# A change to a kernel

A Trainium2 kernel in raw Bass. Each change is traced through the code before it is run; then its result is given, and at the end why.

## The inputs

From the reference program:

~~~python
kernel_name = 'mk_xattn_ffn_d1_seqx_r2_4f4bd9'
~~~

The reference program's inputs, by name, type and shape:

~~~text
x: float32 [8, 512, 2048]
ctx_4096: float32 [8, 512, 2048]
L0_ffn_A_w: float32 [512, 2048]
L0_ffn_B_w: float32 [2048, 512]
L0_ffn_Wq_w: float32 [16, 2048]
L0_ffn_keys: float32 [64, 16]
~~~

## The kernel

This version passes the check below. Parts that the changes do not touch are left out, as marked.

~~~python
from contextlib import ExitStack
import numpy as np
import concourse.bass as bass
from concourse import mybir
F32 = mybir.dt.float32
F32R = mybir.dt.float32r
ALU = mybir.AluOpType
ACT = mybir.ActivationFunctionType
B, L, D = 8, 512, 2048
P = 128
CH = 512
GPB = D // CH
GROUPS = B * GPB
LT = L // P
CT = CH // P
# ... lines 16 to 18 left out
NFFN, EXPERTS, RANK, RDIM, TOPE = 512, 64, 8, 16, 16
# ... lines 20 to 25 left out
RING = 4
ROWS = np.concatenate([np.arange(P), 511 - np.arange(P), 255 - np.arange(P), 256 + np.arange(P)])
LAST_ROW = P
def transform_tables():
    H = L // 2
    p = np.arange(P)
    cos, sin, pi = np.cos, np.sin, np.pi
    def alt(n):
        return 1.0 - 2.0 * (n % 2)
    cyc = [2 * p, 2 * p + 1]
    neg = [8 * p + 1, 8 * p + 5]
    fwd = []
    for par in range(2):
        th = 2 * pi * np.outer(p + 0.5, cyc[par]) / L
# ... lines 40 to 46 left out
    for par in range(2):
        near = 2 * pi * np.outer(p + 0.5, neg[par]) / (2 * L)
        far = 2 * pi * np.outer(255 - p + 0.5, neg[par]) / (2 * L)
# ... lines 50 to 54 left out
    for par in range(2):
# ... lines 56 to 58 left out
        if par == 0:
            even[0] = alt(np.arange(P + 1)) / L
            odd[0] = 0.0
            even -= even[:, P:]
# ... lines 63 to 93 stand in the diff
    neg_cos, neg_sin = ([both(fn, neg[par], 2 * L) for par in range(2)] for fn in (cos, sin))
    for half, n in enumerate((p, 255 - p)):
        cyc_cos[0][half][0] /= 2
# ... lines 97 to 107 left out
def build_program(nc, x, ctx, a_w, b_w, wq_w, keys, tables, out):
    with ExitStack() as st:
        place = [st]
        def sb(name, shape, dt=F32):
            return place[0].enter_context(nc.sbuf_tensor(name, shape, dt))
# ... lines 113 to 117 left out
        def sem(name):
            return st.enter_context(nc.semaphore(name))
# ... lines 120 to 126 left out
        xfs, v_cyc, v_neg = [None, None], [None, None], [None, None]
        xfs[0], half_fold, stat_in = sb("xf0", [P, 4, CH]), sb("half_fold", [P, 4, CH]), sb("stat_in", [P, LT, CH])
        xfs[1], vf = sb("xf1", [P, 4, CH]), sb("vf", [P, 4, CH])
        fwd, v_last = sb("fwd", [P, 13, P]), sb("v_last", [P, CH])
        v_cyc[0], v_neg[0] = sb("v_cyc0", [P, 6, CH]), sb("v_neg0", [P, 6, CH])
        p_f, lags = sb("p_f", [P, 4, CH]), sb("lags", [P, L])
# ... lines 133 to 140 stand in the diff
        ones, rstd, shift = sb("ones", [P, 2]), sb("rstd", [P, LT]), sb("shift", [P, LT])
        consts = sb("consts", [P, 1 + 2 * LT])
        top, exp_top = sb("top", [P, CT, 16]), sb("exp_top", [P, CT, TOPK])
        neg_max, exp_sum, inv_sum = sb("neg_max", [P, CT]), sb("exp_sum", [P, CT]), sb("inv_sum", [P, CT])
        evac_ps = [ps(f"evac{s}", [P, CH]) for s in range(2)]
        lag_ps = [ps(f"lag{s}", [P, L]) for s in range(2)]
        pair_ps = ps("pair", [P, 4, CH])
# ... lines 148 to 159 left out
        scores, rest = sb("scores", [P, EXPERTS]), sb("rest", [P, EXPERTS])
# ... lines 161 to 166 left out
        z_ps, sc_ps, zt_ps = ps("z", [P, NFFN]), ps("score_sums", [P, 512]), ps("zt", [P, KN, P])
        out_ps = [ps(f"out{n}", [P, 512]) for n in range(2)]
# ... lines 169 to 176 stand in the diff
        consts_set, squares_summed = sem("consts_set"), sem("squares_summed")
        x_loaded = [sem(f"x_loaded{n}") for n in range(2)]
        v_loaded, last_loaded, normed = sem("v_loaded"), sem("last_loaded"), sem("normed")
        v1_loaded = sem("v1_loaded")
# ... lines 181 to 191 stand in the diff
        small_loaded, xin_loaded, out_stored = sem("small_loaded"), sem("xin_loaded"), sem("out_stored")
        cin_loaded, c_added = sem("cin_loaded"), sem("c_added")
        part_loaded = [sem(f"part_loaded{n}") for n in range(PARTS)]
        part_hi, part_lo, pool_low = sem("part_hi"), sem("part_lo"), sem("pool_low")
# ... lines 196 to 215 left out
        def at_group(arr, k, r, off):
# ... lines 217 to 223 stand in the diff
            return isinstance(i, int) and i == n
# ... lines 225 to 228 left out
        def evac_wt(i, n):
            return 12 * i + 4 + n - (8 if is_step(i, GROUPS) else 0)
# ... lines 231 to 236 left out
        def prod_x(i, n):
            return n if is_step(i, 0) else 6 * i - 4 + n
        def prod_w(i, n):
# ... lines 240 to 252 stand in the diff
        NORM_STEPS = LT + 1
# ... lines 254 to 261 left out
        HALVES = (slice(0, D // 2), slice(D // 2, D))
# ... lines 263 to 290 left out
        def _(sp):
# ... lines 292 to 306 left out
            sp.dma_start(fwd[:].rearrange("p n m -> p (n m)"), tables["fwd"]).then_inc(fwd_loaded, 16)
            sp.dma_start(ones[:], tables["ones"]).then_inc(fwd_loaded, 16)
            load_last(-1, 1, 0)
            load_stat(-1, 0, stat_in[:], stat_loaded)
# ... lines 311 to 317 stand in the diff
                if is_step(i, 0):
                    sp.wait_ge(stat_used, LT * 2)
                    load_stat(-1, 1, stat_in[:], stat_loaded)
                if i + 2 < GROUPS:
# ... lines 322 to 328 stand in the diff
                    if not is_step(i, 1):
                        sp.wait_ge(evac_ready, evac_neg(i, 3) + 1)
# ... lines 331 to 422 left out
        def _(pe):
            def split_mm(out, lhs_hi, lhs_lo, rhs_hi, rhs_lo, start, stop):
                nc.tensor.matmul(out, lhs_hi, rhs_hi, start=start, stop=False)
                nc.tensor.matmul(out, lhs_hi, rhs_lo, start=False, stop=False)
                return nc.tensor.matmul(out, lhs_lo, rhs_hi, start=False, stop=stop)
# ... lines 428 to 456 left out
            def body(k, r, a, b, f, s):
# ... lines 458 to 468 left out
                def x_spectrum(n):
# ... lines 470 to 478 left out
                    for part, (t, fold) in enumerate(((4, 0), (1, 3)) if n == 0 else ((2, 2), (3, 1))):
                        last = nc.tensor.matmul(pair_ps[:, 2 * n + part, :], fwd[:, t, :], xfs[i % 2][:, fold, :], start=True, stop=True)
                    last.then_inc(pair_ready, 1)
                def ctx_negacyclic(blocks):
                    for n in blocks:
# ... lines 484 to 488 left out
                        first, second = (3, 1) if n % 2 == 0 else (0, 2)
                        nc.tensor.matmul(evac_ps[n % 2][:], fwd[:, t, :], v[:, first, :], start=True, stop=False)
# ... lines 491 to 503 stand in the diff
                def turn_weights():
                    if is_step(i, 1):
                        pe.wait_ge(tables_loaded, 16 * 4)
                    if is_step(i, GROUPS):
# ... lines 508 to 519 stand in the diff
                        for t in range(CT):
                            last = nc.tensor.transpose(turned(l)[:, t * P:(t + 1) * P], pick[:, t, l * P:(l + 1) * P], ident[:])
                        last.then_inc(evac_ready, 1)
# ... lines 523 to 540 left out
                def second_corr():
                    for t in (2, 3):
                        pe.wait_ge(corr_summed, corr_at(i, t - 2, 1))
                        for row in (0, 2, 3):
                            lag_share(t, row)
                        lag_share(t, 1).then_inc(lag_ready, 1)
                def weights_spectrum(n):
# ... lines 548 to 569 stand in the diff
                    return nc.tensor.matmul(pair_ps[:, bank, :], back[:, 3 * bank + n, :], r_f[:, row, :], start=n == 0, stop=n == 2)
# ... lines 571 to 589 left out
                if b:
                    for n in range(4):
# ... lines 592 to 607 stand in the diff
                        out_row(bank, 0)
                        out_row(bank, 1)
# ... lines 610 to 684 left out
        def _(dve):
            held = [0]
            def hold(sem_, value):
                dve.wait_ge(sem_, value)
                nc.vector.memset(pace[:, held[0] % 32:held[0] % 32 + 1], 0.0)
                held[0] += 1
            def statistics(src, q, n, tiles=range(LT)):
                for j in tiles:
                    op = nc.vector.bn_stats(bn_x[:, j, q, :], src[:, j, :])
                    if n is not None:
                        op.then_inc(stat_used, 1)
# ... lines 696 to 757 left out
            def tile_normalizer(t):
# ... lines 759 to 766 left out
                nc.vector.scalar_tensor_tensor(rstd2[:, col], root2, 1.5, near2, ALU.add, ALU.mult).then_inc(norm2_ready, 1)
                dve.wait_ge(norm2_ready, 2 * t + 1)
                nc.vector.scalar_tensor_tensor(shift2[:, col], mean2[:, 0:1], -1.0, rstd2[:, col],
                                               ALU.mult, ALU.mult).then_inc(norm2_ready, 1)
# ... lines 771 to 786 stand in the diff
                        if is_step(i, 0):
                            dve.wait_ge(fwd_loaded, 32)
# ... lines 789 to 791 left out
                def add_constant():
                    dve.wait_ge(dc_scaled, i + 1)
                    dve.wait_ge(prod_ready, prod_x(i, 0) + 1)
                    dc = v_cyc[cur][0:1, 0, :]
                    nc.vector.tensor_tensor(dc, dc, lag_ps[0][0:1, :], ALU.add).then_inc(dc_ready, 1)
                def cosine_sums(tiles):
                    for second in (0, 1):
                        for t in tiles:
                            cos_in = e[:, t, 0:2 * P].rearrange("p (s n) -> p s n", n=P)[:, :, 1:]
                            cos_ps, sin_ps = (lag_ps[t % 2][:, h * 2 * P:(h + 1) * 2 * P].rearrange("p (s n) -> p s n", n=P)[:, :, 1:]
                                              for h in range(2))
                            if not second:
                                dve.wait_ge(cos_copied, CT * i + t + 1)
                                op = nc.vector.tensor_tensor(cos_ps, cos_in, sin_ps, ALU.add)
                            else:
                                dve.wait_ge(lag_folded, corr_at(i, t, 0))
                                op = nc.vector.tensor_tensor(sin_ps, cos_in, sin_ps, ALU.subtract)
                            op.then_inc(lag_folded, 1)
                def half_sums(tiles, stages):
                    for second in stages:
                        for t in tiles:
                            high = lag_ps[t % 2][:].rearrange("p (h s n) -> p h s n", s=2, n=P)[:, :, 0, :]
                            low, total = (e[:, t, h * 2 * P:(h + 1) * 2 * P].rearrange("p (h n) -> p h n", n=P) for h in (1, 0))
                            if not second:
                                dve.wait_ge(low_copied, CT * i + t + 1)
                                op = nc.vector.tensor_tensor(total, high, low, ALU.add)
                            else:
                                dve.wait_ge(corr_summed, corr_at(i, t, 0))
                                op = nc.vector.tensor_tensor(low, high, low, ALU.subtract)
                            op.then_inc(corr_summed, 1)
                def sums_of(tiles):
                    cosine_sums(tiles)
                    half_sums(tiles, (0, 1))
                def topk(t, stage):
                    if stage == 0:
# ... lines 827 to 863 stand in the diff
                        statistics(stat_in, 2, 2, (1,))
                if is_step(i, 0):
                    dve.wait_ge(stat_loaded, 16)
                    statistics(stat_in, 0, 0)
                if a:
                    for n in range(2):
# ... lines 870 to 895 stand in the diff
                    dve.wait_ge(stat_loaded, 64)
                    statistics(r_f, 3, 3)
                woven = a and b and not is_step(i, 1)
# ... lines 899 to 906 stand in the diff
                if b:
                    for n in range(4):
                        blk = W_BLOCKS[n]
                        dve.wait_ge(pair_ready, pair_w(i, n) + 1)
                        if n == 0:
                            dve.wait_ge(minus_done, 4 * i)
                            dve.wait_ge(evac_act, 6 * i)
# ... lines 914 to 928 stand in the diff
                    tile_low(0, 1)
# ... lines 930 to 934 left out
                    half_statistics(1, 1, 1)
# ... lines 936 to 949 stand in the diff
                    dve.wait_ge(even_copied, i)
                    dve.wait_ge(pair_ready, pair_out(i, 1) + 1)
                    nc.vector.tensor_tensor(att_sb[:, 0:2, :], att_sb[:, 2:4, :], pair_ps[:, 2:4, :], ALU.add)
                    nc.vector.tensor_tensor(att_sb[:, 2:4, :], att_sb[:, 2:4, :], pair_ps[:, 2:4, :], ALU.subtract).then_inc(att_done, 1)
# ... lines 954 to 1053 left out
        def _(act):
# ... lines 1055 to 1098 left out
            def norm_tile(t, slot):
                act.wait_ge(norm2_ready, 2 * t + 2)
                col = bass.ds(t, 1)
                nc.scalar.activation(xn[:], rows[slot][:], ACT.Identity, bias=shift2[:, col],
                                     scale=rstd2[:, col]).then_inc(xn_ready, 1)
# ... lines 1104 to 1108 left out
            def body(k, r, a, b, f, s):
                i = 4 * k + 3 + r
                cur, before = (r + 1) % 2, r % 2
# ... lines 1112 to 1117 left out
                def copy_even():
# ... lines 1119 to 1121 left out
                    nc.scalar.activation(att_sb[:, 2:4, :], pair_ps[:, 0:2, :], ACT.Copy).then_inc(even_copied, 1)
                def weigh(g, t):
# ... lines 1124 to 1133 stand in the diff
                        nc.scalar.activation(e[:, t, 0:2 * P], lag_ps[t % 2][:, 0:2 * P], ACT.Copy).then_inc(cos_copied, 1)
                    for t in tiles:
                        act.wait_ge(lag_folded, corr_at(i, t, 1))
                        nc.scalar.activation(e[:, t, 2 * P:L].rearrange("p (h n) -> p h n", n=P),
# ... lines 1138 to 1147 stand in the diff
                    if b and not is_step(i, 1):
                        act.wait_ge(prod_ready, prod_w(i - 1, 3) + 1)
                    for part in range(2):
# ... lines 1151 to 1158 left out
                if a:
                    for part in range(2):
                        evac_from(part, evac_cyc(i, 2 + part), v_cyc[cur][:, 3 + part, :])
                    if is_step(i, 1):
                        last_exponentials()
                        evac_from(0, evac_neg(i, 0), v_neg[cur][:, 0, :])
                    for n in range(2):
                        minus(v_cyc[cur][:, 3 * n + 2, :], v_cyc[cur][:, 3 * n, :], 6 * i + 2 * n + 1)
# ... lines 1167 to 1182 stand in the diff
                    nc.scalar.activation(lag_ps[0][0:1, :], v_last[0:1, :], ACT.Copy, scale=float(L)).then_inc(dc_scaled, 1)
                    minus(v_neg[cur][:, 2, :], v_neg[cur][:, 0, :], 6 * i + 5)
# ... lines 1185 to 1193 stand in the diff
                    root(k + 2)
# ... lines 1195 to 1204 stand in the diff
                if i + 2 < GROUPS and r == 3:
                    norm_inputs(k, r, 2)
                    norm(k, r, 2, range(LT))
                if is_step(i, GROUPS):
# ... lines 1209 to 1212 left out
                    act.wait_ge(lag_ready, CT * GROUPS)
                    part_high(2)
                    act.wait_ge(prod_ready, prod_w(i, 1) + 1)
                    norm_tile(0, 0)
# ... lines 1217 to 1235 stand in the diff
                    for t in (2, 3):
                        top_exp(i, t)
# ... lines 1238 to 1244 stand in the diff
                    for q in range(3):
# ... lines 1246 to 1306 left out
        def _(pool):
# ... lines 1308 to 1318 left out
            def end_fold_x(g):
# ... lines 1320 to 1322 left out
                nc.gpsimd.tensor_tensor(xf[:, 2:4, :], half_fold[:, 0:4:2, :], half_fold[:, 1:4:2, :], ALU.subtract).then_inc(x_ready, 1)
            def begin_fold_v(g):
                pool.wait_ge(v_loaded, 16 * g)
                pool.wait_ge(x_ready, g + 1)
# ... lines 1327 to 1335 stand in the diff
                nc.gpsimd.tensor_tensor(dst, prod[:, slot, 0:2, :], prod[:, slot, 2:4, :], ALU.add).then_inc(add_done, 1)
            def fold_w(g, t):
                pool.wait_ge(weighted, CT * g + t + 1)
                lag = e[:, t, :].rearrange("p (s h n) -> p s h n", h=2, n=P)
                up, down = lag[:, :, 0, 1:], lag[:, :, 1, 1:]
# ... lines 1341 to 1351 stand in the diff
                done = 3 * (m - 2)
                pool.wait_ge(norm_step, NORM_STEPS * m + 1)
                nc.gpsimd.tensor_tensor(off, mean, near_mean[:], ALU.add).then_inc(var_step, 1)
# ... lines 1355 to 1360 left out
            def normalizers(m):
                mv, y = norm_x
                near, root = y[:, :, 0], y[:, :, 1]
# ... lines 1364 to 1390 left out
            first = prod[:, 1, :, :]
# ... lines 1392 to 1396 left out
            second = r_f[:, 4:8, :]
# ... lines 1398 to 1401 left out
            def body(k, r, a, b, f, s):
# ... lines 1403 to 1406 left out
                if f and b:
# ... lines 1408 to 1418 stand in the diff
                    add_half(1, 0, 1, 0)
                if a:
                    if not is_step(i, 0):
                        pool.wait_ge(lag_ready, CT * i)
# ... lines 1423 to 1438 left out
                if b:
                    if not is_step(i, 1):
                        pool.wait_ge(pair_ready, pair_out(i - 1, 1) + 1)
# ... lines 1442 to 1449 stand in the diff
                if is_step(i, GROUPS - 1):
                    add_half(0, 0, 0, 1)
                if is_step(i, GROUPS):
# ... lines 1453 to 1464 stand in the diff
                    for h in range(2):
# ... lines 1466 to 1488 left out
def kernel(**inputs):
# ... lines 1490 to 1495 left out
    for name in _INS:
        a = _np.ascontiguousarray(laid_out(name, _np.asarray(inputs[name])))
        arrays[f"in_{name}_dram"] = a
        args.append(nc.dram_tensor(f"in_{name}_dram", a.shape, _mybir.dt.from_np(a.dtype), kind="ExternalInput").ap())
# ... lines 1500 to 1506 left out
~~~

## The check

Each version is built for the chip and then run in the instruction-level simulator with its race detector on. The run must end, and the outputs must be finite and agree with the reference within bounds. A version can fail by a data race, a semaphore race, a deadlock, NaN or inf, wrong values, a read of memory that it has not written, or a refusal by the build. The simulator fills memory that was never written with NaN and refuses most reads of bytes that still belong to an earlier tile.

## Change 1, to the kernel above

~~~diff
--- before.py
+++ after.py
@@ -63,31 +63,29 @@
         evens.append(even)
         odds.append(odd)
     lags = [evens[0][:, :P], evens[1][:, :P], odds[1], odds[0][:, 1:P]]
-    near = [p, np.where(p == 0, P, H - p)]
     wts = []
     for par in range(2):
-        for fn in (cos, sin):
-            for half in range(2):
-                f = cyc[par].copy()
-                if par == 0:
-                    f[0] = H
-                m = fn(2 * pi * np.outer(near[half], f) / L)
-                if fn is cos:
-                    m -= 1.0
-                    if half == 0:
-                        m[0] = alt(f) - 1.0
-                elif half == 0:
-                    m[0] = 0.0
-                if par == 0 and fn is sin:
-                    m[:, 0] = 0.0
-                wts.append(m)
+        f = cyc[par].copy()
+        if par == 0:
+            f[0] = H
+        th = 2 * pi * np.outer(p, f) / L
+        c, s = cos(th), sin(th)
+        if par == 0:
+            c -= 1.0
+            c[0] = (cos(pi * f / 2) - 1.0) / 2
+            s[0] = 0.0
+            s[:, 0] = 0.0
+        else:
+            c[0] = 0.5
+            s[0] = sin(pi * f / 2) / 2
+        wts += [c, s]
     for par in range(2):
-        for fn in (cos, sin):
-            for half in range(2):
-                m = fn(2 * pi * np.outer(near[half], neg[par]) / (2 * L))
-                if half == 0 and fn is sin:
-                    m[0] = sin(pi * neg[par] / 2)
-                wts.append(m)
+        near, far = (2 * pi * np.outer(n, neg[par]) / (2 * L) for n in (p, H - p))
+        c, s = [cos(near), cos(far)], [sin(near) - 0.5, sin(far) - 0.5]
+        c_at, s_at = cos(pi * neg[par] / 4), sin(pi * neg[par] / 4)
+        c[0][0], c[1][0] = (c_at + 1.0) / 2, (c_at - 1.0) / 2
+        s[0][0], s[1][0] = s_at / 2 - 0.5, s_at / 2
+        wts += c + s
     def both(fn, f, length):
         return [2.0 * fn(2 * pi * np.outer(f, n + 0.5) / length) / (2 * L) for n in (p, 255 - p)]
     cyc_cos, cyc_sin = ([both(fn, cyc[par], L) for par in range(2)] for fn in (cos, sin))
@@ -133,8 +131,9 @@
         sb("apart", [P, CH])
         e, pick = sb("e", [P, CT, L]), sb("pick", [P, CT, L])
         v_neg[1], v_cyc[1] = sb("v_neg1", [P, 6, CH]), sb("v_cyc1", [P, 6, CH])
-        w_hi, w_lo = sb("w_hi", [P, LT, CH], F32R), sb("w_lo", [P, LT, CH], F32R)
-        wts_hi, wts_lo = sb("wts_hi", [P, 16, P], F32R), sb("wts_lo", [P, 16, P], F32R)
+        w_sb, w_cyc = sb("w_sb", [P, LT, CH]), sb("w_cyc", [P, 4, CH])
+        wts = sb("wts", [P, 12, P])
+        sb("apart2", [P, 20, P])
         prod = sb("prod", [P, 2, 4, CH])
         r_f, back = sb("r_f", [P, 8, CH]), sb("back", [P, 12, P])
         att_sb = sb("att_sb", [P, 4, CH])
@@ -169,8 +168,7 @@
         tp_ps.append(ps("tp2", [P, 4, P]))
         tp_ps.append(zt_ps)
         start_loaded = [sem(f"start_loaded{n}") for n in range(GPB)]
-        tables_loaded, fwd_loaded, tables_split, x0_half = (
-            sem("tables_loaded"), sem("fwd_loaded"), sem("tables_split"), sem("x0_half"))
+        tables_loaded, fwd_loaded, x0_half = sem("tables_loaded"), sem("fwd_loaded"), sem("x0_half")
         stat_loaded, stat_used = sem("stat_loaded"), sem("stat_used")
         stat_summed, near_done, var_step = sem("stat_summed"), sem("near_done"), sem("var_step")
         norm_step, root_done, norm_ready = sem("norm_step"), sem("root_done"), sem("norm_ready")
@@ -181,11 +179,12 @@
         x_half, x_ready, v_half, v_ready = sem("x_half"), sem("x_ready"), sem("v_half"), sem("v_ready")
         evac_ready, evac_act, evac_dve, minus_done = sem("evac_ready"), sem("evac_act"), sem("evac_dve"), sem("minus_done")
         dc_scaled, dc_ready, dc_put = sem("dc_scaled"), sem("dc_ready"), sem("dc_put")
-        w_hi_done, w_lo_done = sem("w_hi_done"), sem("w_lo_done")
+        w_copied, cyc_folded, edges_done = sem("w_copied"), sem("cyc_folded"), sem("edges_done")
         pair_ready, prod_ready, add_done = sem("pair_ready"), sem("prod_ready"), sem("add_done")
         lag_ready, cos_copied, lag_folded, low_copied, corr_summed = (
             sem("lag_ready"), sem("cos_copied"), sem("lag_folded"), sem("low_copied"), sem("corr_summed"))
-        topk_step, exp_done, inv_done, picked = sem("topk_step"), sem("exp_done"), sem("inv_done"), sem("picked")
+        topk_step = [sem(f"topk_step{t}") for t in range(CT)]
+        exp_done, inv_done, picked = sem("exp_done"), sem("inv_done"), sem("picked")
         weighted, w_folded, first_folded = sem("weighted"), sem("w_folded"), sem("first_folded")
         even_copied, att_done, stored = sem("even_copied"), sem("att_done"), sem("stored")
         rows_loaded = [[sem(f"rows_loaded{n}_{h}") for h in range(2)] for n in range(RING)]
@@ -217,7 +216,7 @@
             q, later = quarter(r, off)
             return arr[bass.ds(k + later, 1), :, :, q * CH:(q + 1) * CH].rearrange("o p j c -> (o p) j c")
         def turned(l):
-            return (evac_ps[0][:], pair_ps[:, 2, :], pair_ps[:, 3, :], evac_ps[1][:])[l]
+            return (pair_ps[:, 2, :], evac_ps[0][:], pair_ps[:, 3, :], evac_ps[1][:])[l]
         def left_in(t):
             return evac_ps[t][:] if t < 2 else lag_ps[t - 2][:]
         def is_step(i, n):
@@ -240,13 +239,15 @@
             return 6 * i - 2 + n - (2 if is_step(i, GROUPS) else 0)
         def corr_at(i, t, second):
             return 8 * i + 4 * (t // 2) + 2 * second + t % 2 + 1
-        def topk_at(i, t, stage):
-            return 24 * i + 12 * (t // 2) + 2 * stage + t % 2 + 1
+        def topk_at(i, stage):
+            return 6 * i + stage + 1
         def exp_at(i, t, small):
             return 8 * i + 4 * (t // 2) + 2 * small + t % 2 + 1
         W_BLOCKS = (2, 3, 0, 1)
-        W_FOLDS = 14
-        SPLITS = 2
+        W_FOLDS = 12
+        W_ORDER = (1, 0, 2, 3)
+        W_EDGES = 3
+        CYC_FOLDS = 4
         def folded_of(g, t):
             return first_folded if g == GROUPS - 1 and t < 2 else w_folded
         NORM_OPS = 5
@@ -311,7 +312,7 @@
             sp.dma_start(att_sb[:], at_group(ctx_t, -1, 1, 1)).then_inc(v1_loaded, 16)
             sp.dma_start(lags[:], tables["lags"]).then_inc(tables_loaded, 16)
             sp.dma_start(ident[:], tables["ident"]).then_inc(tables_loaded, 16)
-            sp.dma_start(r_f[:, 0:4, :].rearrange("p n c -> p (n c)"), tables["wts"]).then_inc(tables_loaded, 16)
+            sp.dma_start(wts[:].rearrange("p n m -> p (n m)"), tables["wts"]).then_inc(tables_loaded, 16)
             sp.dma_start(back[:].rearrange("p n m -> p (n m)"), tables["back"]).then_inc(tables_loaded, 16)
             def body(k, r, a, b, f, s):
                 i = 4 * k + 3 + r
@@ -322,7 +323,6 @@
                     sp.wait_ge(pair_ready, pair_x(i, 1) + 1)
                     load_x(k, r, 2)
                 if is_step(i, 1):
-                    sp.wait_ge(tables_split, SPLITS)
                     sp.wait_ge(stat_loaded, 48)
                     load_stat(-1, 3, r_f[:, 0:4, :], stat_loaded)
                 if f:
@@ -491,13 +491,13 @@
                         nc.tensor.matmul(evac_ps[n % 2][:], fwd[:, t + 1, :], v[:, second, :], start=False, stop=True).then_inc(evac_ready, 1)
                 def turn_last():
                     pe.wait_ge(first_folded, W_FOLDS // 2)
-                    for l in (0, 3, 1, 2):
-                        if l == 1:
+                    for l in (1, 3, 0, 2):
+                        if l == 0:
                             pe.wait_ge(att_done, i - 1)
                         for t in (0, 1):
                             nc.tensor.transpose(turned(l)[:, t * P:(t + 1) * P], pick[:, t, l * P:(l + 1) * P], ident[:])
                     pe.wait_ge(w_folded, W_FOLDS * GROUPS - W_FOLDS // 2)
-                    for l in range(LT):
+                    for l in W_ORDER:
                         for t in (2, 3):
                             last = nc.tensor.transpose(turned(l)[:, t * P:(t + 1) * P], pick[:, t, l * P:(l + 1) * P], ident[:])
                         last.then_inc(evac_ready, 1)
@@ -508,12 +508,12 @@
                         turn_last()
                         return
                     pe.wait_ge(w_folded, W_FOLDS * i)
-                    for l in range(LT):
-                        if l == 0 and a:
+                    for l in W_ORDER:
+                        if l == 1 and a:
                             pe.wait_ge(evac_act, 6 * i + 6)
-                        elif l == 1 and a:
+                        elif l == 0 and a:
                             pe.wait_ge(prod_ready, prod_x(i, 1) + 1)
-                        elif l == 1:
+                        elif l == 0:
                             pe.wait_ge(att_done, i - 1)
                         elif l == 3 and a:
                             pe.wait_ge(evac_dve, 2 * i + 2)
@@ -548,22 +548,23 @@
                     blk = W_BLOCKS[n]
                     if n >= 2:
                         pe.wait_ge(prod_ready, prod_w(i, n - 2) + 1)
+                    elif n == 1:
+                        pe.wait_ge(cyc_folded, CYC_FOLDS * i)
                     elif a:
-                        pe.wait_ge(prod_ready, prod_x(i, n) + 1)
-                    elif n == 0:
+                        pe.wait_ge(prod_ready, prod_x(i, 0) + 1)
+                    else:
                         pe.wait_ge(even_copied, i - 1)
-                    else:
-                        pe.wait_ge(att_done, i - 1)
-                    if is_step(i, 1) and n == 0:
-                        pe.wait_ge(tables_split, SPLITS)
-                    cos_in, sin_in = (0, 2) if blk < 2 else (2, 0)
-                    for part, first in sorted(enumerate((cos_in, sin_in)), key=lambda pf: pf[1]):
-                        if n == 0:
-                            pe.wait_ge(w_lo_done, LT * (i - 1) + first + 2)
-                        for h in range(2):
-                            t = 4 * blk + 2 * part + h
-                            last = split_mm(pair_ps[:, 2 * (n % 2) + part, :], wts_hi[:, t, :], wts_lo[:, t, :],
-                                            w_hi[:, first + h, :], w_lo[:, first + h, :], h == 0, h == 1)
+                    if n == 0:
+                        pe.wait_ge(w_copied, LT * i)
+                    for part in range(2):
+                        to = pair_ps[:, 2 * (n % 2) + part, :]
+                        if blk < 2:
+                            last = nc.tensor.matmul(to, wts[:, 2 * blk + part, :], w_cyc[:, (blk + part) % 2 * 2 + part, :],
+                                                    start=True, stop=True)
+                        else:
+                            for h in range(2):
+                                last = nc.tensor.matmul(to, wts[:, 4 * blk - 4 + 2 * part + h, :],
+                                                        w_sb[:, 2 - 2 * part + h, :], start=h == 0, stop=h == 1)
                     last.then_inc(pair_ready, 1)
                 def out_row(bank, n):
                     row = ((5, 7, 0), (4, 6, 1), (5, 7, 2), (4, 6, 3))[bank][n]
@@ -592,16 +593,20 @@
                         weights_spectrum(n)
                         if is_step(i, 1) and n == 1:
                             first_corr()
+                        if a and not is_step(i, 1) and n == 2:
+                            second_corr()
                 if is_step(i, GROUPS):
                     turn_tile(0, 0)
                     turn_tile(0, 1)
-                if a:
+                if is_step(i, 0) or is_step(i, 1):
                     second_corr()
                 if b:
                     pe.wait_ge(prod_ready, prod_w(i, 2) + 1)
+                    pe.wait_ge(add_done, prod_w(i, 0) + 1)
+                    for bank in (0, 1):
+                        out_row(bank, 0)
                     pe.wait_ge(add_done, prod_w(i, 1) + 1)
                     for bank in (0, 1):
-                        out_row(bank, 0)
                         out_row(bank, 1)
                     pe.wait_ge(prod_ready, prod_w(i, 3) + 1)
                     for bank in (2, 3):
@@ -771,16 +776,20 @@
             def body(k, r, a, b, f, s):
                 i = 4 * k + 3 + r
                 cur, before = (r + 1) % 2, r % 2
-                def products(idx, pair, vs, plus_one):
+                def products(idx, pair, vs, cos_plus=0.0, sin_plus=0.0):
                     c_ps, s_ps = (pair_ps[:, 2 * pair + part, :].unsqueeze(1).broadcast_to((P, 2, CH)) for part in range(2))
                     slot = prod[:, pair, :, :]
                     if not (isinstance(idx, int) and idx < 2):
                         dve.wait_ge(add_done, idx - 1)
-                    if plus_one:
-                        nc.vector.scalar_tensor_tensor(slot[:, 0:2, :], c_ps, 1.0, vs[:, 0:2, :], ALU.add, ALU.mult)
+                    if cos_plus:
+                        nc.vector.scalar_tensor_tensor(slot[:, 0:2, :], c_ps, cos_plus, vs[:, 0:2, :], ALU.add, ALU.mult)
                     else:
                         nc.vector.tensor_tensor(slot[:, 0:2, :], c_ps, vs[:, 0:2, :], ALU.mult)
-                    nc.vector.tensor_tensor(slot[:, 2:4, :], s_ps, vs[:, 1:3, :], ALU.mult).then_inc(prod_ready, 1)
+                    if sin_plus:
+                        op = nc.vector.scalar_tensor_tensor(slot[:, 2:4, :], s_ps, sin_plus, vs[:, 1:3, :], ALU.add, ALU.mult)
+                    else:
+                        op = nc.vector.tensor_tensor(slot[:, 2:4, :], s_ps, vs[:, 1:3, :], ALU.mult)
+                    op.then_inc(prod_ready, 1)
                 def evac_sin(n, i=i, cur=cur):
                     dve.wait_ge(evac_ready, evac_neg(i, 2 * n + 1) + 1)
                     if n == 0:
@@ -827,37 +836,42 @@
                         hold(corr_summed, corr_at(i, t, 1))
                         op = nc.vector.max(top[:, t, 0:8], e[:, t, :])
                     elif stage == 1:
-                        dve.wait_ge(topk_step, topk_at(i, t, 0))
+                        dve.wait_ge(topk_step[t], topk_at(i, 0))
                         op = nc.vector.tensor_scalar(neg_max[:, t:t + 1], top[:, t, 0:1], -1.0, None, ALU.mult)
                     elif stage == 2:
                         if is_step(i, 0) and t == 0:
                             dve.wait_ge(normed, 2 * LT)
                         op = nc.vector.match_replace(pick[:, t, :], top[:, t, 0:8], e[:, t, :], NEG)
                     elif stage == 3:
-                        hold(topk_step, topk_at(i, t, 2))
+                        hold(topk_step[t], topk_at(i, 2))
                         op = nc.vector.max(top[:, t, 8:16], pick[:, t, :])
                     elif stage == 4:
-                        dve.wait_ge(topk_step, topk_at(i, t, 3))
+                        dve.wait_ge(topk_step[t], topk_at(i, 3))
                         op = nc.vector.memset(top[:, t, TOPK:16], NEG)
                     else:
                         if t == 0:
                             dve.wait_ge(evac_act, 6 * i + 6)
-                        hold(topk_step, topk_at(i, t, 4))
+                        hold(topk_step[t], topk_at(i, 4))
                         op = nc.vector.match_replace(left_in(t), top[:, t, 8:16], pick[:, t, :], NEG)
-                    op.then_inc(topk_step, 1)
-                def choose(t):
+                    op.then_inc(topk_step[t], 1)
+                def invert_sum(t):
                     dve.wait_ge(exp_done, exp_at(i, t, True))
                     nc.vector.reciprocal(inv_sum[:, t:t + 1], exp_sum[:, t:t + 1]).then_inc(inv_done, 1)
-                    dve.wait_ge(topk_step, topk_at(i, t, 5))
+                def pick_weights(t):
+                    dve.wait_ge(topk_step[t], topk_at(i, 5))
                     nc.vector.scalar_tensor_tensor(e[:, t, :], left_in(t), NEG, e[:, t, :],
                                                    ALU.is_equal, ALU.mult).then_inc(picked, 1)
+                def choose(t):
+                    invert_sum(t)
+                    pick_weights(t)
                 def topk_stages(pair, stages):
                     for stage in stages:
                         for t in pair:
                             topk(t, stage)
                 def choose_last():
-                    topk_stages((2, 3), (4, 5))
+                    topk_stages((2, 3), (4,))
                     for t in (2, 3):
+                        topk(t, 5)
                         choose(t)
                     if is_step(i, 0):
                         evac_sin(0, 1, before)
@@ -870,26 +884,29 @@
                         dve.wait_ge(pair_ready, pair_x(i, n) + 1)
                         dve.wait_ge(evac_act, 6 * i + 2 * n + 2)
                         dve.wait_ge(minus_done, 4 * i + n + 1)
-                        products(prod_x(i, n), n, v_cyc[cur][:, 3 * n:3 * n + 3, :], False)
+                        products(prod_x(i, n), n, v_cyc[cur][:, 3 * n:3 * n + 3, :])
                         if n == 0 and not (is_step(i, 0) or is_step(i, 1)):
                             evac_sin(0)
                     if s and r == 3 and k + 2 == 1:
                         hold(stat_used, LT * (1 + GPB))
                         dve.wait_ge(norm_ready, NORM_OPS)
                         means(1)
-                    if not is_step(i, 1):
+                    if is_step(i, 0):
                         add_constant()
-                    if is_step(i, 0):
                         evac_sin(0)
                         dve.wait_ge(stat_loaded, 32)
                         statistics(stat_in, 1, 1)
                     evac_sin(1)
+                    if not (is_step(i, 0) or is_step(i, 1)):
+                        add_constant()
                 last_step = is_step(i, GROUPS)
                 if b:
-                    for l in range(LT):
-                        dve.wait_ge(w_hi_done, LT * (i - 1) + l + 1)
-                        nc.vector.tensor_tensor(w_lo[:, l, :], turned(l), w_hi[:, l, :].bitcast(F32),
-                                                ALU.subtract).then_inc(w_lo_done, 1)
+                    dve.wait_ge(w_copied, LT * (i - 1) + 2)
+                    for part in range(2):
+                        if part == 1:
+                            dve.wait_ge(w_copied, LT * i)
+                        for h, op in enumerate((ALU.add, ALU.subtract)):
+                            nc.vector.tensor_tensor(w_cyc[:, 2 * h + part, :], turned(2 * part), w_sb[:, 2 * part + 1, :], op).then_inc(cyc_folded, 1)
                 if is_step(i, 1):
                     add_constant()
                     statistics(stat_in, 2, 2, (2, 3))
@@ -899,8 +916,7 @@
                 if is_step(i, 0):
                     sums_of((0, 1))
                 elif woven:
-                    cosine_sums((0, 1))
-                    half_sums((0, 1), (0,))
+                    sums_of((0, 1))
                 if last_step:
                     tile_normalizer(0)
                     part_low(0)
@@ -914,15 +930,18 @@
                             dve.wait_ge(evac_dve, 2 * i)
                             dve.wait_ge(dc_ready, i)
                         vs = (v_cyc if blk < 2 else v_neg)[before][:, 3 * (blk % 2):3 * (blk % 2) + 3, :]
-                        products(prod_w(i, n), n % 2, vs, blk < 2)
+                        products(prod_w(i, n), n % 2, vs, 1.0 if blk == 0 else 0.0, 0.5 if blk >= 2 else 0.0)
                         if n == 0 and s and r == 3:
                             invert(k + 2)
                         if is_step(i, 1) and n == 1:
                             sums_of((0, 1))
                         elif woven and n == 0:
-                            half_sums((0, 1), (1,))
-                        elif woven and n < 3:
-                            topk(n - 1, 0)
+                            topk_stages((0, 1), (0,))
+                        elif woven and n == 2:
+                            topk(0, 1)
+                            topk(0, 2)
+                            topk(1, 1)
+                            topk(0, 3)
                 if last_step:
                     part_low(1)
                     tile_low(0, 0)
@@ -936,14 +955,34 @@
                     tile_mean(1)
                     tile_normalizer(1)
                 if a:
-                    topk_stages((0, 1), range(1 if woven else 0, 6))
-                    if is_step(i, 0):
-                        dve.wait_ge(stat_loaded, 48)
-                        statistics(stat_in, 2, 2, (0,))
-                    for t in (0, 1):
-                        choose(t)
-                    sums_of((2, 3))
-                    topk_stages((2, 3), range(4))
+                    if woven:
+                        topk(1, 2)
+                        topk(0, 4)
+                        topk(1, 3)
+                        topk(0, 5)
+                        topk(1, 4)
+                        invert_sum(0)
+                        topk(1, 5)
+                        pick_weights(0)
+                        invert_sum(1)
+                        cosine_sums((2, 3))
+                        pick_weights(1)
+                        half_sums((2, 3), (0, 1))
+                        topk_stages((2, 3), (0,))
+                        topk(2, 1)
+                        topk(2, 2)
+                        topk(3, 1)
+                        topk(3, 2)
+                        topk_stages((2, 3), (3,))
+                    else:
+                        topk_stages((0, 1), range(6))
+                        if is_step(i, 0):
+                            dve.wait_ge(stat_loaded, 48)
+                            statistics(stat_in, 2, 2, (0,))
+                        for t in (0, 1):
+                            choose(t)
+                        sums_of((2, 3))
+                        topk_stages((2, 3), range(4))
                 if is_step(i, GROUPS - 1):
                     choose_last()
                 if b:
@@ -1124,10 +1163,13 @@
                     act.wait_ge(inv_done, CT * g + t + 1)
                     act.wait_ge(picked, CT * g + t + 1)
                     nc.scalar.activation(e[:, t, :], e[:, t, :], ACT.Copy, scale=inv_sum[:, t:t + 1]).then_inc(weighted, 1)
-                def middle_copy(g, t):
-                    both = slice(t, t + 2)
-                    act.wait_ge(weighted, CT * g + t + 2)
-                    nc.scalar.activation(pick[:, both, 0:L:2 * P], e[:, both, 2 * P::-2 * P], ACT.Copy).then_inc(folded_of(g, t), 1)
+                def edges(g, tiles):
+                    for t in tiles:
+                        act.wait_ge(weighted, CT * g + t + 1)
+                        first, second, third, fourth = (e[:, t, n * P:n * P + 1] for n in range(4))
+                        nc.scalar.activation(third, third, ACT.Identity, bias=first, scale=-1.0).then_inc(edges_done, 1)
+                        nc.scalar.activation(pick[:, t, P:P + 1], second, ACT.Identity, bias=fourth).then_inc(edges_done, 1)
+                        nc.scalar.activation(pick[:, t, 3 * P:3 * P + 1], fourth, ACT.Identity, bias=second, scale=-1.0).then_inc(edges_done, 1)
                 def lag_copies(tiles):
                     for t in tiles:
                         act.wait_ge(lag_ready, CT * i + t + 1)
@@ -1138,10 +1180,10 @@
                                              lag_ps[t % 2][:].rearrange("p (h s n) -> p h s n", s=2, n=P)[:, :, 1, :],
                                              ACT.Copy).then_inc(low_copied, 1)
                 def big_exp(g, t):
-                    act.wait_ge(topk_step, topk_at(g, t, 2))
+                    act.wait_ge(topk_step[t], topk_at(g, 2))
                     nc.scalar.activation(e[:, t, :], e[:, t, :], ACT.Exp, bias=neg_max[:, t:t + 1]).then_inc(exp_done, 1)
                 def top_exp(g, t):
-                    act.wait_ge(topk_step, topk_at(g, t, 3))
+                    act.wait_ge(topk_step[t], topk_at(g, 3))
                     nc.scalar.activation(exp_top[:, t, :], top[:, t, 0:TOPK], ACT.Exp, bias=neg_max[:, t:t + 1],
                                          accum_out=exp_sum[:, t:t + 1]).then_inc(exp_done, 1)
                 if a:
@@ -1167,16 +1209,19 @@
                         if is_step(i, 1) and n == 0:
                             for t in (2, 3):
                                 weigh(i - 1, t)
+                    if b and not is_step(i, 1):
+                        edges(i - 1, (0, 1))
                 if is_step(i, 0):
                     norm(k, r, 1, range(LT), pick)
                 if b and a:
                     if not is_step(i, 1):
                         for t in (2, 3):
                             weigh(i - 1, t)
-                    middle_copy(i - 1, 2)
                 if a:
                     if not is_step(i, 1):
                         evac_from(0, evac_neg(i, 0), v_neg[cur][:, 0, :])
+                    if b:
+                        edges(i - 1, (2, 3))
                     act.wait_ge(last_loaded, 16 * (i + 1))
                     if not is_step(i, 0):
                         act.wait_ge(picked, CT * (i - 1) + 3)
@@ -1185,9 +1230,9 @@
                     evac_from(0, evac_neg(i, 2), v_neg[cur][:, 3, :])
                     minus(v_neg[cur][:, 5, :], v_neg[cur][:, 3, :], 6 * i + 6)
                 if b:
-                    for l in range(LT):
-                        act.wait_ge(evac_ready, evac_wt(i, l) + 1)
-                        nc.scalar.activation(w_hi[:, l, :], turned(l), ACT.Copy).then_inc(w_hi_done, 1)
+                    for n, l in enumerate(W_ORDER):
+                        act.wait_ge(evac_ready, evac_wt(i, n) + 1)
+                        nc.scalar.activation(w_sb[:, l, :], turned(l), ACT.Copy).then_inc(w_copied, 1)
                 if a:
                     lag_copies((0, 1))
                 if s and r == 3:
@@ -1195,10 +1240,6 @@
                 if i + 2 < GROUPS and r != 3:
                     norm_inputs(k, r, 2)
                     norm(k, r, 2, range(LT))
-                if is_step(i, 0):
-                    act.wait_ge(tables_loaded, 16 * 4)
-                    nc.scalar.activation(wts_hi[:].rearrange("p n m -> p (n m)"),
-                                         r_f[:, 0:4, :].rearrange("p n c -> p (n c)"), ACT.Copy).then_inc(tables_split, 1)
                 if i > 1 and i + 2 < GPB * (B - 1):
                     row_sums(i + 2)
                     row_squares(i + 2)
@@ -1217,19 +1258,21 @@
                     act.wait_ge(first_folded, W_FOLDS // 2)
                     act.wait_ge(w_folded, W_FOLDS * GROUPS - W_FOLDS // 2)
                     part_high(3)
+                if a:
+                    big_exp(i, 0)
                 if b:
                     act.wait_ge(add_done, prod_w(i, 2) + 1)
                     act.wait_ge(dc_ready, i)
                     nc.scalar.activation(r_f[0:1, 0, :], v_cyc[before][0:1, 0, :], ACT.Copy).then_inc(dc_put, 1)
                 if a:
-                    for t in (0, 1):
-                        big_exp(i, t)
+                    big_exp(i, 1)
                     for t in (0, 1):
                         top_exp(i, t)
                     lag_copies((2, 3))
                     for t in (0, 1):
                         weigh(i, t)
-                    middle_copy(i, 0)
+                    if is_step(i, 0):
+                        edges(i, (0, 1))
                 if is_step(i, GROUPS - 1):
                     for t in (2, 3):
                         big_exp(i, t)
@@ -1238,7 +1281,7 @@
                     copy_even()
                     for t in (2, 3):
                         weigh(i, t)
-                    middle_copy(i, 2)
+                    edges(i, range(CT))
                 if is_step(i, GROUPS):
                     act.wait_ge(prod_ready, prod_w(i, 3) + 1)
                     act.wait_ge(dc_put, i)
@@ -1327,9 +1370,10 @@
                 nc.gpsimd.tensor_tensor(half_fold[:, 0:2, :], vf[:, 0:4:2, :], vf[:, 1:4:2, :], ALU.add)
             def middle_fold_v(g):
                 nc.gpsimd.tensor_tensor(half_fold[:, 2:4, :], vf[:, 0:4:2, :], vf[:, 1:4:2, :], ALU.subtract).then_inc(v_half, 1)
-            def end_fold_v(g):
+            def third_fold_v(g):
                 pool.wait_ge(v_half, g + 1)
                 nc.gpsimd.tensor_tensor(vf[:, 0:2, :], half_fold[:, 0:4:2, :], half_fold[:, 1:4:2, :], ALU.add)
+            def end_fold_v(g):
                 nc.gpsimd.tensor_tensor(vf[:, 2:4, :], half_fold[:, 0:4:2, :], half_fold[:, 1:4:2, :], ALU.subtract).then_inc(v_ready, 1)
             def add_products(idx, slot, dst):
                 pool.wait_ge(prod_ready, idx + 1)
@@ -1341,11 +1385,12 @@
                 sums, rests = (pick[:, t, h * 2 * P:(h + 1) * 2 * P].rearrange("p (s n) -> p s n", n=P)[:, :, 1:] for h in range(2))
                 nc.gpsimd.tensor_tensor(sums, up, down, ALU.add).then_inc(folded_of(g, t), 1)
                 nc.gpsimd.tensor_tensor(rests, up, down, ALU.subtract).then_inc(folded_of(g, t), 1)
-                if t % 2 == 1:
-                    both = slice(t - 1, t + 1)
-                    up, down = e[:, both, P:P + 1], e[:, both, 3 * P:3 * P + 1]
-                    nc.gpsimd.tensor_tensor(pick[:, both, P:P + 1], up, down, ALU.add).then_inc(folded_of(g, t), 1)
-                    nc.gpsimd.tensor_tensor(pick[:, both, 3 * P:3 * P + 1], up, down, ALU.subtract).then_inc(folded_of(g, t), 1)
+            def fold_edges(g, t):
+                both, folded = slice(t, t + 2), folded_of(g, t)
+                pool.wait_ge(edges_done, W_EDGES * (CT * g + t + 2))
+                near, far, rest = pick[:, both, 0:L:2 * P], pick[:, both, P:L:2 * P], e[:, both, 2 * P::-2 * P]
+                nc.gpsimd.tensor_tensor(near, far, rest, ALU.add).then_inc(folded, 1)
+                nc.gpsimd.tensor_tensor(far, far, rest, ALU.subtract).then_inc(folded, 1)
             def variance(m):
                 mean, var = norm_x[0][:, :, 0], norm_x[0][:, :, 1]
                 squares, off, off_square = (total_x[:, n, :] for n in range(3))
@@ -1408,11 +1453,14 @@
                     begin_fold_x(i + 1)
                     if not is_step(i, 1):
                         middle_fold_x(i + 1)
+                if b:
+                    fold_edges(i - 1, 0)
                 if s and r == 3 and k + 2 > 1:
                     variance(k + 2)
                 if b:
                     for t in (2, 3):
                         fold_w(i - 1, t)
+                    fold_edges(i - 1, 2)
                 if is_step(i, 1):
                     middle_fold_x(2)
                 if is_step(i, GROUPS):
@@ -1442,8 +1490,10 @@
                     for n in range(4):
                         blk = W_BLOCKS[n]
                         add_products(prod_w(i, n), n % 2, r_f[:, 2 * blk:2 * blk + 2, :])
-                        if n == 1 and f:
+                        if n == 0 and f:
                             middle_fold_v(i + 1)
+                        if n == 2 and f:
+                            third_fold_v(i + 1)
                         if n == 0 and s and r == 3:
                             pool.wait_ge(normed, LT * (i + 2))
                             normalizers(k + 2)
@@ -1453,12 +1503,6 @@
                     add_half(1, 0, 1, 1)
                 if f and not is_step(i, 0):
                     end_fold_v(i + 1)
-                if is_step(i, 0):
-                    pool.wait_ge(tables_split, 1)
-                    nc.gpsimd.tensor_tensor(wts_lo[:].rearrange("p n m -> p (n m)"),
-                                            r_f[:, 0:4, :].rearrange("p n c -> p (n c)"),
-                                            wts_hi[:].rearrange("p n m -> p (n m)").bitcast(F32),
-                                            ALU.subtract).then_inc(tables_split, 1)
             steps(body)
             def tile_step(u, k, r, a, b, f):
                 if later_tile(u):
~~~

### Trace

1. The diff, in order.
- Tables: `wts` drops from 16 to 12 blocks, with new row-0 values and 0.5 offsets.
- Buffers: `w_hi, w_lo, wts_hi, wts_lo` become `w_sb, w_cyc, wts`, plus the unused `apart2`.
- Semaphores: `tables_split, w_hi_done, w_lo_done` go; `w_copied, cyc_folded, edges_done` come; `topk_step` becomes one per t.
- `turned` swaps 0 and 1; `topk_at`, `W_FOLDS=12`, `W_ORDER` change.
- SP: `wts` is loaded directly; one wait is removed.
- PE: transpose order, plain F32 spectra, earlier `second_corr`, earlier `out_row(bank, 0)`.
- DVE: `products` offsets, later `add_constant`, `w_cyc` folds, reordered top-k.
- ACT: `edges` replaces `middle_copy`, one `w_sb` copy, earlier `big_exp(i, 0)`.
- Pool: `fold_edges`, a split `end_fold_v`, no table split.

2. Space. Old: w_hi and w_lo 8192 B each, wts_hi and wts_lo 8192 B each, 32768 B per partition. New: w_sb 8192, w_cyc 8192, wts 12·128·4 = 6144, apart2 20·128·4 = 10240, again 32768 B. No growth.

3. Row 0 algebra. Let A=e[0], B=e[256], S=e[128]+e[384], D=e[128]-e[384]. `edges` leaves e[256]=A-B, pick[128]=S, pick[384]=D. In `fold_edges`, `near` is columns 0,256, `far` is 128,384 and `rest` is 256,0. So pick[0]=S+A-B, pick[256]=D+A, pick[128]=S-(A-B), pick[384]=D-A. The second operation reads `far` before replacing it, and the first only reads it.

4. Does the negacyclic row match? The cosine uses w_sb 2 and 3: (c_at+1)/2·(D+A)+(c_at-1)/2·(D-A) = c_at·D+A, which is lags 128/384 and lag 0. The sine uses w_sb 0 and 1: s_at·S-0.5(S+A-B). The other rows add -0.5(1-A-B-S), as the softmax weights sum to 1. The total excess is -0.5+B. `sin_plus` 0.5 cancels the -0.5. The old code gave lag 256 the factor sin(pi·neg/2), and neg is 8p+1 or 8p+5, so that factor is 1. It agrees.

5. Does the cyclic part match? w_cyc[0]=w0+w1, [2]=w0-w1, [1]=w2+w3, [3]=w2-w3. Block 0 picks index 0 for cosine and 3 for sine; block 1 picks 2 and 1. For lag H-n the cosine keeps its sign for even f and flips for odd f; the sine does the opposite. Row 0: even cosine 2S·(cos(pi f/2)-1)/2; even sine 0; odd cosine 0.5·2(A-B)=A-B; odd sine 2D·sin(pi f/2)/2. Lag 256 contributes alt(f)-1=0 for even f. Only block 0 carries -1, and `1.0 if blk == 0` restores it. Table indices are 2·blk+part (0..3), then 4·blk-4+.. (4..11): 12 blocks, all filled.

6. Fold counts. `fold_w` gives 2 per tile, 8 per group; `fold_edges` gives 2 per pair, 4 per group; 12 = `W_FOLDS`. In the last group t<2 gives 4+2=6 to `first_folded`, the awaited `W_FOLDS // 2`; the remainder is 12·GROUPS-6.

7. `edges_done` is 3 per tile, in tile order. Step 0: `edges(i, (0, 1))`. Step 1 skips (0,1) and does `edges(0, (2, 3))`. Steps 2 to GROUPS-1 do both pairs of i-1. Step GROUPS-1 ends with all four tiles of its own group, and step GROUPS adds none. Pool's `W_EDGES * (CT * g + t + 2)` is 6 for g=0,t=0 and 12 for t=2. Only ACT increments it. Each edge waits on `weighted`, so the read of `e` on the same queue is ordered.

8. Do `edges` and `fold_w` collide? `fold_w` uses `1:` in each 128-column quarter, while `edges` and `fold_edges` touch only columns 0,128,256,384. Top-k reads of `pick` are complete, since `weigh` waits on `picked`. The next writer of `e`, `lag_copies`, follows copies awaiting `evac_ready`, and PE issued those transposes after `w_folded`. Closed.

9. Transposes. Order 1,0,2,3 is bank evac0, pair2, pair3, evac1. `l == 1` waits `evac_act`, `l == 0` waits `prod_x(i, 1)`, which covers pair2 and pair3, and `l == 3` waits `evac_dve`. ACT walks the same order with `evac_wt(i, n)`. In `turn_last`, pair banks wait on `att_done` at l=0.

10. DVE folds. After LT(i-1)+2, w_sb 1 and ACT's read of turned(0) are done; after LT·i, turned(2) and w_sb 3. PE n=0 writes pair 0,1 while DVE reads pair 2,3: different banks. PE n=1 rewrites 2,3 only after `cyc_folded` reaches 4i. Block 2 and block 3 spectra need all w_sb, and n=0 waits `w_copied` LT·i. Blocks 0 and 1 read w_cyc after that same fold wait.

11. Overwrites in the next step. DVE rewrites w_cyc after its own `pair_ready` wait at n=3. ACT rewrites w_sb after later PE transposes; the Trainium skill (TensorE) states matmuls complete in program order, and PE passed `cyc_folded`, so DVE's w_sb reads are also over. Closed.

12. Table load. PE waits `tables_loaded` 64 at step 1 in `turn_weights`, before any weights spectrum; the full count of four DMAs satisfies the skill's DMA rule.

13. Top-k. Per t the stages run 0..5 in order, so 6i+stage+1 holds. Woven: t0 runs 0; 1,2,3; 4,5; t1 runs 0; 1; 2; 3; 4; 5. Stage 2 follows a stage 1 that waited on stage 0. `big_exp(i, 0)` waits stage 2, hence after DVE's read of e[0]. exp_done order is big0, big1, top0, top1, matching `exp_at`; `pick_weights` follows `invert_sum` of its own tile.

14. Could the early `big_exp` or `second_corr` lock? DVE issues stage 2 of t0 after products n=2, with no ACT exponent awaited. t1's stage 2 comes after n=3, and ACT meanwhile waits for `add_done` of n=2 only. `second_corr` waits for the two `corr_summed` values that `sums_of((0, 1))` produced before n=0. Then `cosine_sums((2, 3))` needs ACT's top_exp(1), whose stage 3 is already issued. No cycle.

15. Does `fold_edges` block Pool against ACT? ACT's (0,1) edges follow the cyclic evacuations; the (2,3) edges follow `evac_neg(i, 0)`, whose v was folded by Pool in the preceding step. At GROUPS all edges were issued in step GROUPS-1. No printed wait returns to this Pool position.

16. Past steps 0 and 1, `add_constant` now follows `evac_sin(1)`. ACT's `dc_scaled` precedes it and needs only `picked`. Whether PE awaits `dc_ready` before the fourth negacyclic block lies in omitted lines; `evac_wt` at 12i+4 places all neg increments before the weights. No printed line makes a cycle.

17. `out_row(bank, 0)` uses rows 5 and 4, block 2, which is n=0: `prod_w(i, 0) + 1` matches. n=1 uses rows 7 and 6, block 3, awaiting prod_w 1. Banks remain separate.

18. v folds. `middle_fold_v` at n=0 reads vf; `third_fold_v` waits `v_half` before writing vf; `end_fold_v` follows. Every step with f past step 0 runs the b loop. Operands are legal: STT has one PSUM input, Pool touches only SBUF, ACT bias is a `[P,1]` column.

19. Weighing: no fault was reached. The riskiest new access is Pool's in-place `fold_edges` on columns written by ACT, closed by `pool.wait_ge(edges_done, W_EDGES * (CT * g + t + 2))`. The residual doubt is the unseen PE order around `dc_ready`. The forecast is a pass.

Verdict before the run: it passes the check (chance of passing: 80 in 100).

### Result

The version passed the check. It also gave the right result on a Trainium2 chip.

## Why change 1 passed

A near version failed with a data race:

~~~text
PsumBankConflict: PSUM bank conflict (core 0): DVE READ(pair) and the earlier Activation READ(pair) both use PSUM bank 6, partitions 0-31, and nothing orders them: the earlier instruction is Activation instruction #72 and engine DVE is only synchronized with Activation instructions through #71.
Prior Instruction I-12357 : ACT Activation wait:S[evac_ready]>=18 out=[dt.float32@w_sb_set:[[2048, 128], [1, 512]]] in=[dt.float32@pair_set+1024:[[2048, 128], [1, 512]], 0, 1, 0] func=ActivationFunctionType.Copy  update:S[w_copied]++1
[cut]
~~~

From that version to this one:

~~~diff
--- before.py
+++ after.py
@@ -902,6 +902,5 @@
                 last_step = is_step(i, GROUPS)
                 if b:
-                    dve.wait_ge(evac_ready, evac_wt(i, 1) + 1)
-                    dve.wait_ge(w_copied, LT * (i - 1) + 1)
+                    dve.wait_ge(w_copied, LT * (i - 1) + 2)
                     for part in range(2):
                         if part == 1:
~~~

The easiest place to break is the first fold on VectorE. It reads `turned(0)`, now `pair_ps[:, 2, :]`, together with `w_sb[:, 1, :]`. ScalarE walks `W_ORDER`: its first copy fills `w_sb[:, 1, :]` and its second reads that same PSUM bank.

The near version waited for `evac_ready`, so the transposes were there, and for `LT * (i - 1) + 1`, so `w_sb[:, 1, :]` was there. The data was ready, but ScalarE's second copy could still be reading the bank. The message shows this: instruction #72 waits `evac_ready>=18`, which is `evac_wt(1, 1) + 1` = 12+4+1+1, and reads `pair_set+1024`, slice 2. VectorE is ordered only through #71.

`dve.wait_ge(w_copied, LT * (i - 1) + 2)` adds #72 to what is waited for. The fold of `turned(2)` waits for `LT * i`, all four copies. In the kernel before the change, each VectorE read of `turned(l)` waited for `w_hi_done` of the same `l`.

The deciding rule comes from the message and the Trainium skill's PSUM page, which agree: two engines may not access one bank and quadrant at once, reads against reads included. The chip run of this version gave the right result; the near version on a chip is not run.

The trace in hindsight. The forecast was right. Step 10 decided it: "After LT(i-1)+2, w_sb 1 and ACT's read of turned(0) are done", with `LT * i` for turned(2). It did not state the read-against-read bank rule, and step 19 ranked `fold_edges` as riskier.

Step 16 is false in "needs only `picked`": before `dc_scaled`, ScalarE also runs `act.wait_ge(last_loaded, 16 * (i + 1))`. Step 14's "only" is too narrow in the same way: between the two `big_exp` calls ScalarE also runs `act.wait_ge(dc_ready, i)`, which VectorE's `add_constant` of the step before satisfies. Step 16 also leaned on left-out lines for `dc_ready`, and step 15 for the fold of v before step 1. The pass settles the doubt that either could lock in the tested run.

To carry over. When a change lets one engine read a PSUM bank that another engine is copying out, check that something orders that read after the other engine's copy of that same bank, not only after the copy that produces its second operand; two engines' reads of one bank and quadrant also conflict when nothing orders them.
